# Windowed attention, projection, layer normalisation and sign-weight feed-forward on eight cores

A Trainium2 kernel in raw Bass for eight cores, and a series of changes to it. Each change is traced through the code, then its result is given.

Each core handles 1024 tokens and their halo: five engine programs run in one block, and semaphores order them. The tensor engine first transposes the normalised input and forms V. It then runs 64 attention steps in a software pipeline in which the vector engine masks scores, the scalar engine takes exponentials, the GpSimd engine adds the bias and normalises, and the sync queue transposes the probabilities by DMA. A tail of slots follows: projection blocks rotate over the PSUM banks and are evacuated by the vector engine, and the normalised rows go through `xnb` back into `attnT`. The feed-forward blocks then multiply `attnT` by the sign weights in `Wf`. `bank_mm` counts finished blocks and `evacd` counts evacuations, so a bank is reused only after it has been read.

## The inputs

The reference program's inputs, by name, type and shape, before any split over the cores:

~~~text
L0_attn_x: float32 [1, 8192, 2048]
L0_attn_qkv_w: float32 [6144, 2048]
L0_attn_proj_w: float32 [2048, 2048]
L0_attn_proj_b: float32 [2048]
L0_ffn_weight: float32 [2048, 2048]
L0_ffn_gamma: float32 [2048]
L0_ffn_beta: float32 [2048]
L0_ffn_ln_weight: float32 [2048]
L0_ffn_ln_bias: float32 [2048]
~~~

## The kernel

This version passes the check below. Parts that the changes do not touch are left out, as marked.

~~~python
import numpy as np
import ml_dtypes
import concourse.bass as bass
import concourse.mybir as mybir
from concourse.bass_utils import run_bass_kernel_spmd
F32 = mybir.dt.float32
BF16 = mybir.dt.bfloat16
FP8 = mybir.dt.float8e4
U8 = mybir.dt.uint8
AF = mybir.ActivationFunctionType
ALU = mybir.AluOpType
AX = mybir.AxisListType
D = 2048
HD = 64
NCORES = 8
OWN = 1024
HALO = 8
NT = 8
TOK = OWN + 2 * HALO
KWIN = 144
KG = 347
SW = NT * KWIN
PSTEP = 5 * 128
NEG = -1.0e30
EPS = 1e-5
SEQ = 8192
NB = 512
HALFW = 8 * NB
FULLW = 16 * NB
VROW = 8 * 128
V_ITEMS = ([(0, vt) for vt in range(8)] + [(0, 8)] + [(1, vt) for vt in range(8)]
           + [(2, vt) for vt in range(8)] + [(2, 8)] + [(3, vt) for vt in range(8)])
STEPS = 64
LAG_S = 3
LAG_T = LAG_S + 4
QUERIES = 2 * KWIN
ACT_APPLIES = (0, 5, 7)
LEAD = 1
FFN0 = 1 + NT - LEAD
SLOTS = FFN0 + NT
NBANK = 8
HS = 1024
ATT_STRIPS = 27
class Count:
    def __init__(self, nc, name):
        self.sem = nc.alloc_semaphore(name)
        self.n = 0
    def on(self, inst):
        self.n += 1
        inst.then_inc(self.sem, 1)
        return self.n
def build_program():
    nc = bass.Bass("TRN2", target_bir_lowering=False)
    x_hbm = nc.dram_tensor("x_shard", [OWN + 2 * HALO, D], F32, kind="ExternalInput").ap()
    qk_strips = nc.dram_tensor("qk_strips", [32, 128, 16, 128], F32, kind="ExternalInput").ap()
    v_w = nc.dram_tensor("v_w", [4, 128, FULLW], F32, kind="ExternalInput").ap()
    proj_wt = nc.dram_tensor("proj_wt", [4, 128, FULLW], F32, kind="ExternalInput").ap()
    ffn_wt = nc.dram_tensor("ffn_wt", [D, D], F32, kind="ExternalInput").ap()
    bias_bc = nc.dram_tensor("bias_bc", [3, 128, D], F32, kind="ExternalInput").ap()
    lnwb_bc = nc.dram_tensor("lnwb_bc", [2, 128, D], BF16, kind="ExternalInput").ap()
    masks = nc.dram_tensor("masks", [2, 128, SW], BF16, kind="ExternalInput").ap()
    ident_in = nc.dram_tensor("ident", [128, 128], BF16, kind="ExternalInput").ap()
    y_hbm = nc.dram_tensor("y_scratch", [OWN, D], F32, kind="Internal").ap()
    sc_scr = nc.dram_tensor("sc_scr", [1], F32, kind="Internal").ap()
    out_hbm = nc.dram_tensor("out", [OWN, D], F32, kind="ExternalOutput").ap()
    def sem(name):
        return nc.alloc_semaphore(name)
# ... lines 68 to 76 left out
    nc.alloc_sbuf_tensor("arena", [128, at_f + size_f - nc.sbuf_base], U8)
    def place(name, cols, dtype, at, rows=128):
        return nc.alloc_sbuf_tensor_at(name, [rows, cols], dtype, offset=at)
# ... lines 80 to 102 left out
    VTOK = place("VTOK", 16 * VROW, BF16, at_v)
# ... lines 104 to 110 left out
    QT = place("QT", 2 * OWN, BF16, at_f + 51840)
# ... lines 112 to 122 left out
    xnb = place("xnb", 2 * D, BF16, at_f + 57344)
    gam = place("gam", D, F32, at_wp)
    bet = place("bet", D, F32, at_wp + 8192)
    fbuf = place("fbuf", 3 * D, F32, at_wp + 16384)
    ybuf = place("ybuf", 2 * D, F32, at_wp + 40960)
    attnT3 = attnT[:].rearrange("p (k c) -> p k c", c=OWN)
    lnT3 = lnT[:].rearrange("p (k c) -> p k c", c=TOK)
    VTOK4 = VTOK[:].rearrange("p (h t c) -> p h t c", t=8, c=128)
    Vt4 = Vt[:].rearrange("p (h s c) -> p h s c", s=4, c=128)
    banks = [nc.alloc_psum_tensor(f"bank{i}", [128, NB], F32) for i in range(8)]
    vbanks = banks[0:4]
    tpx = [banks[4][:].bitcast(BF16), banks[5][:].bitcast(BF16)]
    qkbanks = banks[0:3]
    sbanks = banks[3:5]
    obank = banks[6]
    mbanks = [banks[7], banks[2], banks[0], banks[1], banks[3], banks[4], banks[5], banks[6]]
    ident_in_sem = sem("ident_in")
    consts = sem("consts")
    var_ready = sem("x_var_ready")
    padded = sem("padded")
    x_in = [sem(f"x_in{u}") for u in range(9)]
    rstd_ready = sem("x_rstd_ready")
    applied_v = sem("x_applied_v")
    applied_s = sem("x_applied_s")
    half_tx = sem("x_half_transposed")
# ... lines 148 to 157 left out
    def xs(u):
        slot = (u - 1) % 5
        if u == 0:
            return xhalo[:]
        return xbuf[:, slot * D:(slot + 1) * D] if slot < 3 else (xbuf3 if slot == 3 else xbuf4)[:]
    def x_rows(u):
        return 2 * HALO if u == 0 else 128
    def x_applied(u):
        count = len([i for i in range(u + 1) if (i in ACT_APPLIES) == (u in ACT_APPLIES)])
        return (applied_s if u in ACT_APPLIES else applied_v), count
    def ls(u):
        return lnbf[:, u % 2 * D:(u % 2 + 1) * D]
    def mvc(u, i, n=1):
        return mv[:, 4 * u + i:4 * u + i + n]
    def x_evac(u, half):
        src = tpx[half].rearrange("p (k c) -> p k c", c=128)
        parts = [(0, 0, 8), (8, 8 + OWN, 8)] if u == 0 else [(0, 8 + 128 * (u - 1), 128)]
        return [(lnT3[:, half * 8:(half + 1) * 8, do:do + wd], src[:, :, so:so + wd]) for so, do, wd in parts]
    def v_evac(n):
        ng, vt = V_ITEMS[n]
        return (VTOK4[:, 4 * ng:4 * ng + 4, vt, :], vbanks[n % 4][:].rearrange("p (h c) -> p h c", c=128))
    def v_end(ng, b, h2):
        p0 = 32 * (2 * (b % 2) + h2)
        return Vt4[p0:p0 + 16, 4 * ng:4 * ng + 4, b // 2, 64 * h2:64 * h2 + 64]
    def v_by_dve(n):
        return V_ITEMS[n][1] == 8 or n % 2 == 0
    def v_evacuated(n):
        count = len([i for i in range(n + 1) if v_by_dve(i) == v_by_dve(n)])
        return (v_evv if v_by_dve(n) else v_evs), count
# ... lines 187 to 193 left out
    k_evs = sem("k_evacuated_s")
    mask_in = [sem("maskm_in"), sem("maskb_in")]
    score_mm = sem("score_mm")
    masked = sem("masked")
    biased = sem("biased")
    maxed = sem("maxed")
    exped = sem("exped")
    recip = sem("recip")
    normed = sem("normed")
    p_tr = [sem("p_transposed0"), sem("p_transposed1")]
    p_ev = sem("p_evacuated")
    o_mm = sem("o_mm")
    o_evv = sem("o_evacuated_v")
    o_evs = sem("o_evacuated_s")
    fw_in = [sem("f_w_in0"), sem("f_w_in1")]
    signed = sem("f_signed")
    amaxed = sem("f_amaxed")
    def step(g):
        return 0 <= g < STEPS
    def wslot(n):
        return wbf[:, (n % 4) * D:(n % 4 + 1) * D]
    def qt(ph):
        return QT[:, (ph % 2) * OWN:(ph % 2 + 1) * OWN]
    def ktz(ph):
        return KTz[:, (ph % 2) * 2 * TOK:(ph % 2 + 1) * 2 * TOK].rearrange("p (h c) -> p h c", c=TOK)
    def ts(g):
        return tstrip[:, (g % 3) * 4 * KWIN:(g % 3 + 1) * 4 * KWIN]
    def ts3(g):
        return ts(g).rearrange("p (u c) -> p u c", c=KWIN)
    def pu(g):
        return pstrip[:, (g % 2) * PSTEP:(g % 2) * PSTEP + 512].rearrange("p (u c) -> p u c", c=128)
    def p_ends(g):
        return pstrip[:, (g % 2) * PSTEP + 512:(g % 2 + 1) * PSTEP]
    def p_all(g):
        return pstrip[:, (g % 2) * PSTEP:(g % 2 + 1) * PSTEP]
    def pt(g):
        return ptbuf[:, (g % 2) * PSTEP:(g % 2 + 1) * PSTEP]
    def pt_end(g, i):
        return ptail[64 * i:64 * i + 64, (g % 2) * 64 + 32 * i:(g % 2) * 64 + 32 * i + 32].rearrange(
            "p (h c) -> p h c", c=16)
    def window(mask_, g, i):
        b = 2 * (g % 4) + i
        return mask_[:, b * KWIN:(b + 1) * KWIN][:, None, :].broadcast_to([128, 2, KWIN])
    def neg_max(g):
        return soft[:, (g % 4) * 12:(g % 4) * 12 + 4]
    def total(g):
        return soft[:, (g % 4) * 12 + 4:(g % 4) * 12 + 8]
    def rtotal(g):
        return soft[:, (g % 4) * 12 + 8:(g % 4) * 12 + 12]
    def done_groups(G, half):
        return [n for n in range(5 * STEPS // 4) if step(G) and (16 * n + 15) // 10 == 2 * G + half]
    def o_out(g, h2):
        ph, i = divmod(g, 4)
        return (attnT[h2 * 64:h2 * 64 + 64, ph * OWN + 256 * i:ph * OWN + 256 * i + 256]
                .rearrange("p (b c) -> p b c", c=128),
                obank[h2 * 64:h2 * 64 + 64, :].rearrange("p (b h c) -> p b h c", h=2, c=128)[:, :, h2, :])
    def fw_strip(i):
        return ffn_wt[(i // 2) * 128:(i // 2 + 1) * 128, (i % 2) * HS:(i % 2 + 1) * HS]
    def fw_slot(i):
        return fwstage[:, (i % 2) * HS:(i % 2 + 1) * HS]
    def fw_sign(i):
        return Wf[:, (i // 2) * 2 * VROW + (i % 2) * HS:(i // 2) * 2 * VROW + (i % 2 + 1) * HS]
    def att_strip(G):
        kc, odd = divmod(G - 11, 4)
        i = 2 * kc + odd // 2
        return i if kc >= 0 and odd % 2 == 0 and i < ATT_STRIPS else None
# ... lines 260 to 268 left out
    gb_in = [sem("gam_in"), sem("bet_in")]
    bank_mm = sem("t_bank_mm")
    evacd = sem("t_evacd")
    xre_in = sem("t_xre_in")
    a_sq = sem("t_a_sq")
    a_var = sem("t_a_var")
    a_rstd = sem("t_a_rstd")
    y_var = sem("t_y_var")
    y_rstd = sem("t_y_rstd")
    f_var = sem("t_f_var")
    f_rstd = sem("t_f_rstd")
    y_made = sem("t_y_made")
    y_out = sem("t_y_out")
    y_sq = sem("t_y_sq")
    xn_made = sem("t_xn_made")
    xn_tr = [sem(f"t_xn_transposed{j}") for j in range(NT)]
    col_max = sem("t_col_max")
    all_max = sem("t_all_max")
    max_out = sem("t_max_out")
    max_in = sem("t_max_in")
    y_in = [sem("t_y_in0"), sem("t_y_in1")]
    f_made = sem("t_f_made")
    last_made = sem("t_last_made")
    last_sq = sem("t_last_sq")
    last_y = sem("t_last_y")
# ... lines 294 to 303 left out
    def sc(t_, i, n=1):
        return tst[:, t_ * 16 + i:t_ * 16 + i + n]
    def at(t_):
        return abuf[:, (t_ % 3) * D:(t_ % 3 + 1) * D]
    def xb(t_):
        return xnb[:, (t_ % 2) * D:(t_ % 2 + 1) * D]
    def ft(t_):
        return fbuf[:, (t_ % 3) * D:(t_ % 3 + 1) * D]
    def yt(t_):
        return ybuf[:, (t_ % 2) * D:(t_ % 2 + 1) * D]
    def bank(i):
        return mbanks[i % NBANK][:]
    def block(ap, ng):
        return ap[:, ng * NB:(ng + 1) * NB]
    def tail_strips(s):
        return range(ATT_STRIPS + 3 * (s - 1), min(32, ATT_STRIPS + 3 * s)) if s >= 1 else range(0)
    def job(j):
        return 0 <= j < NT
    with nc.Block() as blk:
        @blk.sync
        def _(q):
            q.dma_start(out=xhalo[0:8, :], in_=x_hbm[0:8, :]).then_inc(x_in[0], 16)
            q.dma_start(out=xhalo[8:16, :], in_=x_hbm[OWN + HALO:OWN + 2 * HALO, :]).then_inc(x_in[0], 16)
            q.dma_start(out=ident[:], in_=ident_in).then_inc(ident_in_sem, 16)
            q.wait_ge(*x_applied(7))
            q.wait_ge(*x_applied(8))
            q.dma_start(out=maskm[:], in_=masks[0]).then_inc(mask_in[0], 16)
            q.dma_start(out=maskb[:], in_=masks[1]).then_inc(mask_in[1], 16)
            q.dma_start(out=projb[:], in_=bias_bc[0]).then_inc(projb_in, 16)
            for i in range(2):
                q.dma_start(out=fw_slot(i), in_=fw_strip(i)).then_inc(fw_in[i % 2], 16)
            for g in range(STEPS):
                q.wait_ge(normed, g + 1)
                if g >= 2:
                    q.wait_ge(o_mm, g - 1)
                q.dma_start_transpose(out=pt(g).rearrange("p (u c) -> p u c", c=128), in_=p_all(g)).then_inc(p_tr[g % 2], 16)
            for i in range(ATT_STRIPS + 2, 32):
                q.wait_ge(signed, i - 1)
                q.wait_ge(amaxed, i - 1)
                q.dma_start(out=fw_slot(i), in_=fw_strip(i)).then_inc(fw_in[i % 2], 16)
            def turn(j):
                q.wait_ge(xn_made, j + 1)
                q.dma_start_transpose(out=attnT3[:, :, 128 * j:128 * j + 128], in_=xb(j)).then_inc(xn_tr[j], 16)
            def load_y(t_):
                q.wait_ge(y_out, 16 * (t_ + 1))
                if t_ >= 2:
                    q.wait_ge(out_made, t_ - 1)
                q.dma_start(out=yt(t_), in_=y_hbm[128 * t_:128 * t_ + 128, :]).then_inc(y_in[t_ % 2], 16)
            turn(0)
            turn(1)
            q.wait_ge(all_max, 1)
            q.dma_start(out=sc_scr[None, :], in_=srow[:]).then_inc(max_out, 16)
            q.wait_ge(max_out, 16)
            q.dma_start(out=scalev[:], in_=sc_scr[None, :].to_broadcast((128, 1))).then_inc(max_in, 16)
            for j in range(2, 6):
                turn(j)
            q.wait_ge(bank_mm, gidx[("p", NT - 1, 3)] + 1)
            q.dma_start(out=gam[:], in_=bias_bc[1]).then_inc(gb_in[0], 16)
            q.dma_start(out=bet[:], in_=bias_bc[2]).then_inc(gb_in[1], 16)
            load_y(0)
            load_y(1)
            turn(6)
            turn(7)
            for t_ in range(2, NT):
                load_y(t_)
            for ng in range(4):
                q.wait_ge(out_made, NT + ng)
                q.dma_start(out=block(out_hbm[OWN - 128:OWN, :], ng), in_=block(ft(NT - 1), ng)).then_inc(last_out, 16)
            q.wait_ge(last_out, 64)
        @blk.gpsimd
        def _(g_):
            def load_x(u):
                if u >= 6:
                    g_.wait_ge(*x_applied(u - 5))
                g_.dma_start(out=xs(u), in_=x_hbm[HALO + 128 * (u - 1):HALO + 128 * u, :]).then_inc(x_in[u], 16)
            def load_quarter(i):
                c0 = i * 4 * NB
                g_.dma_start(out=vwbf[:, c0:c0 + 4 * NB], in_=v_w[0][:, c0:c0 + 4 * NB]).then_inc(vq_in[i], 16)
            def load_v(ng):
                g_.dma_start(out=vwbf[:, (ng % 2) * FULLW:(ng % 2 + 1) * FULLW], in_=v_w[ng]
                             ).then_inc(vw_in[ng - 1], 16)
            def load_strip(n):
                if n >= 4:
                    g_.wait_ge(group_mm, 5 * (n // 2 - 1))
                g_.dma_start(out=wslot(n), in_=qk_strips[n // 2 + 16 * (n % 2)].rearrange("p k c -> p (k c)")
                             ).then_inc(qk_in[n % 4], 16)
            def load_proj(ng):
                g_.dma_start(out=Wp[:, ng * FULLW:(ng + 1) * FULLW], in_=proj_wt[ng]).then_inc(wp_in[ng], 16)
            def bias(g, i):
                g_.wait_ge(masked, 2 * g + i + 1)
                g_.tensor_add(ts3(g)[:, 2 * i:2 * i + 2, :], ts3(g)[:, 2 * i:2 * i + 2, :],
                              window(maskb, g, i)).then_inc(biased, 1)
# ... lines 396 to 431 left out
            for G in range(STEPS + LAG_T):
                g, r_ = G - LAG_S, G - LAG_S - 2
                if step(G) and G % 4 in (1, 2) and 1 <= G // 4 < 15:
                    load_strip(2 * (G // 4 + 1) + G % 4 - 1)
                if G == STEPS:
                    g_.wait_ge(group_mm, 5 * STEPS // 4)
                    load_proj(2)
                    load_proj(3)
                    g_.dma_start(out=xre[:], in_=x_hbm[HALO:HALO + 128, :]).then_inc(xre_in, 16)
                    g_.dma_start(out=lnw[:], in_=lnwb_bc[0]).then_inc(lnp_in[0], 16)
                    g_.dma_start(out=lnb[:], in_=lnwb_bc[1]).then_inc(lnp_in[1], 16)
                if step(r_):
                    g_.wait_ge(recip, r_ + 1)
                    if r_ >= 2:
                        g_.wait_ge(p_tr[r_ % 2], 16 * (r_ // 2))
                    g_.tensor_mul(p_ends(r_).rearrange("p (u c) -> p u c", c=32)[:, :, 0:16], ts3(r_)[:, :, 128:KWIN],
                                  rtotal(r_)[:, :, None].broadcast_to([128, 4, 16]))
                    g_.tensor_mul(pu(r_), ts3(r_)[:, :, 0:128],
                                  rtotal(r_)[:, :, None].broadcast_to([128, 4, 128])).then_inc(normed, 1)
                if step(g):
                    bias(g, 0)
                    bias(g, 1)
            for s_ in range(1, SLOTS + 1):
                if s_ == 4:
                    g_.wait_ge(col_max, 1)
                    g_.tensor_reduce(srow[0:1, :], colmax[:], axis=AX.C, op=ALU.max).then_inc(all_max, 1)
                j = s_ - 1
                if job(j):
                    g_.wait_ge(y_made, j + 1)
                    if j:
# ... lines 462 to 473 left out
        def _(t):
            def x_transposes(u):
                t.wait_ge(*x_applied(u))
                rows = x_rows(u)
                for half in range(2):
                    if u:
                        t.wait_ge(tx_v if half == 0 else tx_s, u)
                    for k8 in range(8):
                        kc = half * 8 + k8
                        last = t.transpose(tpx[half][:, k8 * 128:k8 * 128 + rows],
                                           ls(u)[0:rows, kc * 128:(kc + 1) * 128], ident[0:rows, 0:rows])
                    last.then_inc(half_tx, 1)
            def v_bank_free(n):
                if n >= 4:
                    t.wait_ge(*v_evacuated(n - 4))
            def v_part(n, i):
                v_tile(n, 4 * i, 4 * i + 4)
            def v_tile(n, k0, k1):
                ng, vt = V_ITEMS[n]
                if k0 == 0:
                    if vt == 0 and ng:
                        t.wait_ge(vw_in[ng - 1], 16)
                    t.wait_ge(tx_v, min(vt + 1, 8) + 1)
                    t.wait_ge(tx_s, min(vt + 1, 8) + 1)
                    v_bank_free(n)
                if n == 0:
                    t.wait_ge(vq_in[k0 // 4], 16)
                for kc in range(k0, k1):
                    last = t.matmul(vbanks[n % 4][:], lnT[:, kc * TOK + 128 * vt:kc * TOK + 128 * vt + 128],
                                    vwbf[:, (ng % 2) * FULLW + kc * NB:(ng % 2) * FULLW + (kc + 1) * NB],
                                    start=(kc == 0), stop=(kc == 15))
                if k1 == 16:
                    last.then_inc(tile_mm, 1)
            def v_halos(n):
                ng = V_ITEMS[n][0]
                t.wait_ge(vw_in[ng], 16)
                t.wait_ge(tx_v, 9)
                t.wait_ge(tx_s, 9)
                v_bank_free(n)
                for k8 in range(8):
                    for q in range(4):
                        kc = q // 2 * 8 + k8
                        last = t.matmul(vbanks[n % 4][32 * q:32 * q + 2 * HALO, :],
                                        lnT[:, kc * TOK + OWN:kc * TOK + OWN + 2 * HALO],
                                        vwbf[:, (q % 2) * FULLW + kc * NB:(q % 2) * FULLW + (kc + 1) * NB],
                                        start=(k8 == 0), stop=(k8 == 7))
                last.then_inc(tile_mm, 1)
            def qk(n0, n1):
                for n in range(n0, n1):
# ... lines 523 to 541 left out
                    if kc == 15:
                        last.then_inc(group_mm, 1)
            def scores(g, i):
                ph, b = g // 4, 2 * (g % 4) + i
                t.wait_ge(q_ev, 2 * ph + b // 4 + 1)
                t.wait_ge(k_evv, 3 * ph + (128 * b + KWIN - 1) // KG + 1)
                t.wait_ge(k_evs, 3 * ph + (128 * b + KWIN - 1) // KG + 1)
                if 2 * g + i >= 2:
                    t.wait_ge(masked, 2 * g + i - 1)
                elif i == 0:
                    t.wait_ge(*v_evacuated(31))
                t.matmul(sbanks[i][:, 0:QUERIES], qt(ph)[:, 128 * b:128 * b + 128],
                         ktz(ph)[:, :, 128 * b:128 * b + KWIN], start=True, stop=True).then_inc(score_mm, 1)
            def values(g):
                ph = g // 4
                t.wait_ge(p_ev, g + 1)
                if g == 0:
                    t.wait_ge(vt_made, 56)
                else:
                    t.wait_ge(o_evv, g)
                    t.wait_ge(o_evs, g)
                for i in range(2):
                    t.matmul(obank[:, i * 256:i * 256 + 256], VTOK4[:, ph, 2 * (g % 4) + i, :],
                             pt(g)[:, i * 256:i * 256 + 256], start=(i == 0), stop=False)
                last = t.matmul(obank[:].rearrange("p (u c) -> p u c", c=128)[:, :, 112:128], Vt4[:, ph, g % 4, :],
                                ptail[:, (g % 2) * 64:(g % 2) * 64 + 64], start=False, stop=True)
                last.then_inc(o_mm, 1)
            def tail_mm(i, k0, k1):
                stage, t_, ng = order[i]
                for kc in range(k0, k1):
                    if i < 6 and kc in (0, 14, 15):
                        t.wait_ge(o_evv, 4 * max(kc + 1, 14))
                        t.wait_ge(o_evs, 4 * max(kc + 1, 14))
                    if kc == 0:
                        if stage == "p" and t_ < 3:
                            t.wait_ge(wp_in[ng], 16)
                        if i >= NBANK:
                            t.wait_ge(evacd, i - NBANK + 1)
                        elif i == 1 or i == 3:
                            t.wait_ge(k_evv, 45 + k_through[i + 1])
                            t.wait_ge(k_evs, 45 + k_through[i + 1])
                        elif i == 2:
                            t.wait_ge(q_ev, 32)
                        elif i == 7:
                            t.wait_ge(o_evv, STEPS)
                            t.wait_ge(o_evs, STEPS)
                        elif i == 4 or i == 5:
                            t.wait_ge(masked, 2 * STEPS + i - 5)
                    rhs = (Wp[:, (ng * 16 + kc) * NB:(ng * 16 + kc + 1) * NB] if stage == "p"
                           else Wf[:, kc * 2 * VROW + ng * NB:kc * 2 * VROW + (ng + 1) * NB])
                    last = t.matmul(bank(i), attnT[:, kc * OWN + 128 * t_:kc * OWN + 128 * t_ + 128], rhs,
                                    start=(kc == 0), stop=(kc == 15))
                if k1 == 16:
                    last.then_inc(bank_mm, 1)
            t.wait_ge(ident_in_sem, 16)
            x_transposes(0)
            x_transposes(1)
            x_transposes(2)
# ... lines 600 to 630 left out
            v_part(6, 3)
            v_part(7, 1)
            v_part(7, 2)
            v_part(7, 3)
            for n in range(8, len(V_ITEMS)):
                if V_ITEMS[n][1] == 8:
                    v_halos(n)
                else:
                    v_tile(n, 0, 16)
            t.wait_ge(padded, 3)
            for G in range(STEPS + LAG_T):
                g, h = G - LAG_S, G - LAG_T
                def between(part):
                    if step(G):
                        qk(20 * G + 5 * part, 20 * G + 5 * part + 5)
                    else:
                        p = 4 * (G - STEPS) + part
                        for i, kc in early[p * 84 // (4 * LAG_T):(p + 1) * 84 // (4 * LAG_T)]:
                            tail_mm(i, kc, kc + 1)
                between(0)
                if step(g):
# ... lines 652 to 659 left out
            for i in range(6):
                tail_mm(i, 14, 16)
            for i in range(6, len(lead)):
                tail_mm(i, 0, 16)
            for s_ in range(1, SLOTS):
                stage, t_ = ("p", s_ - 1 + LEAD) if s_ < FFN0 else ("f", s_ - FFN0)
                if s_ == FFN0:
                    t.wait_ge(signed, 32)
                if stage == "f":
                    t.wait_ge(xn_tr[t_], 16)
                for ng in range(4):
                    if gidx[(stage, t_, ng)] >= len(lead):
                        tail_mm(gidx[(stage, t_, ng)], 0, 16)
        @blk.scalar
        def _(s):
            def x_copy(u):
                s.wait_ge(half_tx, 2 * u + 2)
                for dst, src in x_evac(u, 1):
                    last = s.copy(dst, src)
                last.then_inc(tx_s, 1)
            def v_copy(n):
                s.wait_ge(tile_mm, n + 1)
                if V_ITEMS[n][1] == 8:
                    if n > 8:
                        s.wait_ge(*v_evacuated(8))
                    for i in range(2):
                        s.copy(vhal[32 * i:32 * i + 2 * HALO, :],
                               vbanks[n % 4][64 + 32 * i:64 + 32 * i + 2 * HALO, :]).then_inc(v_half, 1)
                    return
                dst, src = v_evac(n)
                s.copy(dst, src).then_inc(v_evs, 1)
            def k_copy(gg):
                ph, gi = divmod(gg, 5)
                is_k, c0, wd = groups[gi]
                if is_k:
                    s.wait_ge(group_mm, gg + 1)
                    if ph >= 2:
                        s.wait_ge(score_mm, 8 * (ph - 1))
                    s.copy(ktz(ph)[64:128, 1, c0:c0 + wd], qkbanks[gg % 3][64:128, 0:wd]).then_inc(k_evs, 1)
            def sign(i):
                if i < ATT_STRIPS:
                    s.wait_ge(o_mm, 4 * (i // 2 + 1))
                s.wait_ge(fw_in[i % 2], 16 * (i // 2 + 1))
                s.activation(fw_sign(i), fw_slot(i), AF.Sign, saturate=False).then_inc(signed, 1)
            def rstd(dst, src, n, ready, eps, scale=1.0):
                s.wait_ge(ready, n)
                s.wait_ge(s_own.sem, s_own.on(s.activation(dst, src, AF.Ln, bias=eps[:], scale=scale)))
                return s.activation(dst, dst, AF.Exp, scale=-0.5)
            def x_rstd(u):
                rstd(mvc(u, 2), mvc(u, 1), u + 1, var_ready, epsv).then_inc(rstd_ready, 1)
# ... lines 710 to 742 left out
            v_copy(5)
            x_copy(8)
            v_copy(7)
            for n in range(8, len(V_ITEMS)):
                if n % 2 or V_ITEMS[n][1] == 8:
                    v_copy(n)
            for G in range(STEPS + LAG_T + 1):
                m, h, o = G - LAG_S - 1, G - LAG_T, G - LAG_T - 1
                if step(h):
                    s.wait_ge(p_tr[h % 2], 16 * (h // 2 + 1))
                    if h >= 2:
                        s.wait_ge(o_mm, h - 1)
                    for i in range(2):
                        last = s.copy(pt_end(h, i), pt(h)[64 * i:64 * i + 64, 624:640][:, None, :].broadcast_to([64, 2, 16]))
                    last.then_inc(p_ev, 1)
                if step(o):
                    s.wait_ge(o_mm, o + 1)
                    dst, src = o_out(o, 1)
                    s.copy(dst, src).then_inc(o_evs, 1)
                for gg in done_groups(G - 1, 1):
                    k_copy(gg)
                if step(m):
                    s.wait_ge(maxed, m + 1)
                    for u in range(4):
                        last = s.activation(ts3(m)[:, u, :], ts3(m)[:, u, :], AF.Exp, bias=neg_max(m)[:, u:u + 1],
                                            accum_out=total(m)[:, u:u + 1])
                    last.then_inc(exped, 1)
                for gg in done_groups(G, 0):
                    k_copy(gg)
# ... lines 772 to 778 left out
            for s_ in range(1, SLOTS + 1):
                todo = list(tail_strips(s_))
                j, u = s_ - 1, s_ - FFN0 - 1
                if job(j):
                    s.wait_ge(evacd, gidx[("p", j, 3)] + 1)
                    if j:
                        s.wait_ge(y_sq, j)
# ... lines 786 to 814 left out
                    s.wait_ge(last_sq, 4)
                    s.wait_ge(f_var, NT)
                    s.wait_ge(s_own.sem, s_own.on(s.activation(fin[:, 11:12], fin[:, 7:8], AF.Ln, bias=fin[:, 12:13],
                                                              scale=1.0 / D)))
                    s.activation(fin[:, 11:12], fin[:, 11:12], AF.Exp, scale=-0.5).then_inc(f_rstd, 1)
                    s.wait_ge(last_mean, 1)
                    for ng in (2, 3):
                        s.activation(block(ft(u), ng), block(ft(u), ng), AF.Identity,
                                     bias=fin[:, 13:14]).then_inc(last_centred, 1)
                if job(j):
                    s.wait_ge(y_made, j + 1)
                    s.wait_ge(a_sq, j + 1)
                    if job(u):
                        s.wait_ge(f_sq, u + 1)
                    s.activation(junk[:], at(j), AF.Square, accum_out=sc(j, 10)).then_inc(y_sq, 1)
                    rstd(sc(j, 12), sc(j, 12), j + 1, y_var, eps2, 1.0 + EPS).then_inc(y_rstd, 1)
        @blk.vector
        def _(v):
            def then(inst):
                v.wait_ge(v_own.sem, v_own.on(inst))
            def x_stats(u):
                rows = x_rows(u)
                v.wait_ge(x_in[u], 32 if u == 0 else 16)
                for c in range(4):
                    done = v_own.on(v.bn_stats(bnst[0:rows, 24 * u + 6 * c:24 * u + 6 * c + 6],
                                               xs(u)[:, c * NB:(c + 1) * NB]))
                v.wait_ge(v_own.sem, done)
                if u not in ACT_APPLIES:
                    v.bn_aggr(mvc(u, 0, 2)[0:rows], bnst[0:rows, 24 * u:24 * u + 24]).then_inc(var_ready, 1)
                    return
                then(v.bn_aggr(mvc(u, 0, 2)[0:rows], bnst[0:rows, 24 * u:24 * u + 24]))
                v.tensor_scalar(mvc(u, 0)[0:rows], mvc(u, 0)[0:rows], -1.0, None, ALU.mult).then_inc(var_ready, 1)
            def x_apply(u):
                if u >= 2:
                    v.wait_ge(half_tx, 2 * (u - 2) + 2)
                v.wait_ge(rstd_ready, len([i for i in range(u + 1) if i not in ACT_APPLIES]))
                v.tensor_scalar(ls(u), xs(u), mvc(u, 0), mvc(u, 2), ALU.subtract, ALU.mult).then_inc(applied_v, 1)
            def x_copy(u):
                v.wait_ge(half_tx, 2 * u + 1)
                for dst, src in x_evac(u, 0):
                    last = v.tensor_copy(dst, src)
                last.then_inc(tx_v, 1)
            def v_copy(n):
                ng, vt = V_ITEMS[n]
                v.wait_ge(tile_mm, n + 1)
                if vt == 8:
                    v.wait_ge(vt_clear, 1)
                    for i in range(2):
                        v.wait_ge(v_half, 2 * (n // 16) + i + 1)
                        rows = slice(32 * i, 32 * i + 2 * HALO)
                        for h2 in range(2):
                            cols = slice(64 * h2, 64 * h2 + 64)
                            last = v.tensor_add(v_end(ng + i, 7, h2),
                                                vbanks[n % 4][rows, :].rearrange("p (h c) -> p h c", c=128)[:, :, cols],
                                                vhal[rows, :].rearrange("p (h c) -> p h c", c=128)[:, :, cols])
                    last.then_inc(v_evv, 1)
                    return
                dst, src = v_evac(n)
                v.tensor_copy(dst, src).then_inc(v_evv, 1)
            def mask(g, i):
                if i == 0 and g >= 3:
                    v.wait_ge(normed, g - 2)
                v.wait_ge(score_mm, 2 * g + i + 1)
                v.tensor_mul(ts3(g)[:, 2 * i:2 * i + 2, :], sbanks[i][:, 0:QUERIES].rearrange("p (h c) -> p h c", c=KWIN),
                             window(maskm, g, i)).then_inc(masked, 1)
            def qk_copy(gg):
                ph, gi = divmod(gg, 5)
                is_k, c0, wd = groups[gi]
                v.wait_ge(group_mm, gg + 1)
                if ph >= 2:
                    v.wait_ge(score_mm, 8 * (ph - 1))
                if is_k:
                    v.tensor_copy(ktz(ph)[0:64, 0, c0:c0 + wd], qkbanks[gg % 3][0:64, 0:wd]).then_inc(k_evv, 1)
                else:
                    v.tensor_copy(qt(ph)[:, c0 - 8:c0 - 8 + wd], qkbanks[gg % 3][:, 0:wd]).then_inc(q_ev, 1)
            def amax(i):
                v.wait_ge(fw_in[i % 2], 16 * (i // 2 + 1))
                v.reduce_max(amaxc[:, i:i + 1], fw_slot(i), axis=AX.X,
                             apply_absolute_value=True).then_inc(amaxed, 1)
# ... lines 894 to 923 left out
            v_copy(6)
            v.memset(KTz[:], 0.0).then_inc(padded, 1)
            v.memset(pstrip[:], 0.0).then_inc(padded, 1)
            v.memset(ptail[:], 0.0).then_inc(padded, 1)
            for n in range(8, len(V_ITEMS)):
                if v_by_dve(n):
                    v_copy(n)
            v.wait_ge(padded, 3)
            v.wait_ge(mask_in[0], 16)
            for G in range(STEPS + LAG_T + 1):
                g, m, r_, h = G - LAG_S, G - LAG_S - 1, G - LAG_S - 2, G - LAG_T - 1
                if step(r_):
                    v.wait_ge(exped, r_ + 1)
                    v.reciprocal(rtotal(r_), total(r_)).then_inc(recip, 1)
                for gg in done_groups(G - 1, 1):
                    qk_copy(gg)
                if step(h):
                    v.wait_ge(o_mm, h + 1)
                    dst, src = o_out(h, 0)
                    v.tensor_copy(dst, src).then_inc(o_evv, 1)
                if step(g):
                    mask(g, 0)
# ... lines 946 to 954 left out
            def evac(t_, ng):
                i = gidx[("p", t_, ng)]
                v.wait_ge(bank_mm, i + 1)
                v.scalar_tensor_tensor(at(t_)[:, ng * NB:(ng + 1) * NB], bank(i), 1.0,
                                       projb[:, ng * NB:(ng + 1) * NB], ALU.mult, ALU.add,
                                       accum_out=sc(t_, ng)).then_inc(evacd, 1)
            def evac_ffn(t_, ng):
                i = gidx[("f", t_, ng)]
                if ng == 0 and t_ >= 3:
                    v.wait_ge(out_done[t_ % 3], 16 * (t_ // 3))
                v.wait_ge(bank_mm, i + 1)
                v.tensor_mul(ft(t_)[:, ng * NB:(ng + 1) * NB], bank(i),
                             gam[:, ng * NB:(ng + 1) * NB]).then_inc(evacd, 1)
            def stats_of(total_, squares, mean, var, sq_sem, n, var_sem):
                then(v.tensor_scalar(mean, total_, 1.0 / D, None, ALU.mult))
                then(v.tensor_mul(total_, mean, mean))
                v.wait_ge(sq_sem, n)
                v.tensor_scalar(var, squares, 1.0 / D, total_, ALU.mult, ALU.subtract).then_inc(var_sem, 1)
# ... lines 973 to 977 left out
            for s_ in range(1, SLOTS + 1):
                j, c, u, p = s_ - 1, s_ - 2, s_ - FFN0, s_ - FFN0 - 1
                def take(ng):
                    if s_ < FFN0:
                        if ng == 0 and s_ >= 3:
                            v.wait_ge(y_out, 16 * (s_ - 2))
                        if ("p", s_, ng) not in lead:
                            evac(s_, ng)
                    elif s_ < SLOTS:
                        evac_ffn(u, ng)
                    if u == NT - 1:
                        v.wait_ge(evacd, gidx[("f", u, ng)] + 1)
                        v.scalar_tensor_tensor(block(ft(u), ng), block(ft(u), ng), 1.0, block(bet, ng), ALU.mult, ALU.add,
                                               accum_out=fin[:, ng:ng + 1]).then_inc(last_made, 1)
                if s_ == 3:
                    v.wait_ge(amaxed, 32)
                    v.reduce_max(colmax[:], amaxc[:, 0:32], axis=AX.X).then_inc(col_max, 1)
                if job(c):
                    v.wait_ge(y_sq, c + 1)
                    then(v.scalar_tensor_tensor(ymid[:], at(c), sc(c, 11), lnw[:], ALU.subtract, ALU.mult))
                    v.wait_ge(y_rstd, c + 1)
                    if c >= 2:
                        v.wait_ge(xn_tr[c - 2], 16)
                    v.scalar_tensor_tensor(xb(c), ymid[:], sc(c, 12), lnb[:], ALU.mult, ALU.add).then_inc(xn_made, 1)
                if s_ == FFN0:
                    v.wait_ge(max_in, 16)
                    v.wait_ge(gb_in[0], 16)
                    then(v.tensor_scalar(gam[:], gam[:], scalev[:], None, ALU.mult))
                    v.wait_ge(gb_in[1], 16)
                if job(j):
                    v.wait_ge(evacd, gidx[("p", j, 3)] + 1)
                    then(v.reduce_sum(sc(j, 9), sc(j, 0, 4), axis=AX.X))
                    stats_of(sc(j, 9), sc(j, 4), sc(j, 5), sc(j, 6), a_sq, j + 1, a_var)
                for i in tail_strips(s_):
                    amax(i)
                take(0)
                if p == NT - 1:
# ... lines 1015 to 1023 left out
                    v.scalar_tensor_tensor(fin[:, 12:13], fin[:, 9:10], -1.0 / (D * D), fin[:, 10:11],
                                           ALU.mult, ALU.add).then_inc(f_var, 1)
                    v.tensor_scalar(fin[:, 13:14], fin[:, 8:9], -1.0 / D, None, ALU.mult).then_inc(last_mean, 1)
                    v.wait_ge(last_mean, 1)
                    v.wait_ge(last_sq, 4)
# ... lines 1029 to 1038 left out
                    continue
                if job(p):
                    v.wait_ge(f_made, p + 1)
                    stats_of(sc(p, 13), sc(p, 14), sc(p, 15), sc(p, 14), f_sq, p + 1, f_var)
                if job(j):
                    v.wait_ge(a_rstd, j + 1)
                    v.tensor_mul(sc(j, 8), sc(j, 5), sc(j, 7))
                    v.wait_ge(xre_in, 16 * (j + 1))
                    v.wait_ge(a_sq, j + 1)
                    v.scalar_tensor_tensor(at(j), at(j), sc(j, 7), xre[:], ALU.mult, ALU.add,
                                           accum_out=sc(j, 9)).then_inc(y_made, 1)
                if job(p):
                    v.wait_ge(f_rstd, p + 1)
                    then(v.tensor_mul(sc(p, 15), sc(p, 15), sc(p, 14)))
                    v.tensor_scalar(sc(p, 15), sc(p, 15), sc(p, 8), -1.0, ALU.add, ALU.mult).then_inc(f_bias, 1)
                take(1)
                take(2)
                if job(j):
                    v.wait_ge(y_made, j + 1)
                    stats_of(sc(j, 9), sc(j, 10), sc(j, 11), sc(j, 12), y_sq, j + 1, y_var)
                if job(p):
                    v.wait_ge(y_in[p % 2], 16 * (p // 2 + 1))
                    v.wait_ge(f_normed, p + 1)
                    v.tensor_add(ft(p), ft(p), yt(p)).then_inc(out_made, 1)
                take(3)
                if 0 <= u < NT - 1:
                    v.wait_ge(evacd, gidx[("f", u, 3)] + 1)
                    v.scalar_tensor_tensor(ft(u), ft(u), 1.0, bet[:], ALU.mult, ALU.add,
                                           accum_out=sc(u, 13)).then_inc(f_made, 1)
    return nc
_NC_CACHE = {}
def column_blocks(w):
    return np.ascontiguousarray(w.T.reshape(16, 128, 4, NB).transpose(2, 1, 0, 3).reshape(4, 128, FULLW))
# ... lines 1072 to 1125 left out
def kernel(**inputs):
    in_maps = _host_prep(**inputs)
    if "nc" not in _NC_CACHE:
        _NC_CACHE["nc"] = build_program()
    nc = _NC_CACHE["nc"]
    res = run_bass_kernel_spmd(nc, in_maps, core_ids=list(range(NCORES)))
    out = np.concatenate([np.asarray(res.results[c]["out"]) for c in range(NCORES)], axis=0)
    return out.reshape(1, SEQ, D).astype(np.float32)
~~~

## The check

Each version is built for the chip and then run in the instruction-level simulator with its race detector on. The run must end, and the outputs must be finite and agree with the reference within bounds. A version can fail by a data race (a PSUM bank conflict among them), a semaphore race, a deadlock, NaN or inf, wrong values, a read of memory that it has not written, or a refusal by the build. The simulator fills memory that was never written with NaN and refuses most reads of bytes that still belong to an earlier tile.

## Change 1, to the kernel above

~~~diff
--- before.py
+++ after.py
@@ -569,7 +569,7 @@
             def tail_mm(i, k0, k1):
                 stage, t_, ng = order[i]
                 for kc in range(k0, k1):
-                    if i < 6 and kc in (0, 14, 15):
+                    if i < 4 and kc in (0, 14, 15):
                         t.wait_ge(o_evv, 4 * max(kc + 1, 14))
                         t.wait_ge(o_evs, 4 * max(kc + 1, 14))
                     if kc == 0:
@@ -587,6 +587,8 @@
                             t.wait_ge(o_evs, STEPS)
                         elif i == 4 or i == 5:
                             t.wait_ge(masked, 2 * STEPS + i - 5)
+                        elif i == 6:
+                            t.wait_ge(p_ev, STEPS)
                     rhs = (Wp[:, (ng * 16 + kc) * NB:(ng * 16 + kc + 1) * NB] if stage == "p"
                            else Wf[:, kc * 2 * VROW + ng * NB:kc * 2 * VROW + (ng + 1) * NB])
                     last = t.matmul(bank(i), attnT[:, kc * OWN + 128 * t_:kc * OWN + 128 * t_ + 128], rhs,
~~~

In `tail_mm`, the waits on `o_evv` and `o_evs` at `kc` 0, 14 and 15 now cover blocks below 4 instead of 6, and block 6 gains a wait for `p_ev` to reach `STEPS`. Two things are to be checked: whether blocks 4 and 5 read `attnT` only after its evacuations, and whether `p_ev` reaches `STEPS` without needing block 6.

`o_out` writes phase `g // 4` of `attnT`, so 56 evacuations cover `kc` 0 to 13, 60 cover `kc` 14 and 64 cover `kc` 15. The `early` matmuls begin at `G` = 64. Block 4's `kc` 0 waits for `masked` at 127 and block 5's for 128, and those counts need the scores of step 63, which the same tensor queue issues at `G` = 66. The kernel above ends, so its first early matmul belongs to a block below 4, and it is that block's `kc` 0, which carries `start`. It still waits for 56. In `for i in range(6): tail_mm(i, 14, 16)` block 0 waits for 60 and 64 ahead of blocks 4 and 5 on one in-order stream. Their reads follow the evacuations.

`p_ev` rises once for each `h` from 0 to 63. The last copy waits for `p_tr[1]` at 512 and `o_mm` at 62, both from attention. `values(63)` itself waits for `p_ev` at 64, and its `o_mm` increment precedes the `o_evv` count of 64 that block 0 awaits. Block 6 comes later and finds 64 reached.

Verdict: it passes the check.

Result: the version passed the check.

## Change 2, to the kernel above

This one passes the check and is taken as given; a later change starts from it.

~~~diff
--- before.py
+++ after.py
@@ -38,7 +38,7 @@
 LEAD = 1
 FFN0 = 1 + NT - LEAD
 SLOTS = FFN0 + NT
-NBANK = 8
+NBANK = 6
 HS = 1024
 ATT_STRIPS = 27
 class Count:
@@ -135,7 +135,8 @@
     qkbanks = banks[0:3]
     sbanks = banks[3:5]
     obank = banks[6]
-    mbanks = [banks[7], banks[2], banks[0], banks[1], banks[3], banks[4], banks[5], banks[6]]
+    mbanks = [banks[7], banks[2], banks[0], banks[1], banks[3], banks[4]]
+    tpe = [banks[5][:].bitcast(BF16), banks[6][:].bitcast(BF16)]
     ident_in_sem = sem("ident_in")
     consts = sem("consts")
     var_ready = sem("x_var_ready")
@@ -281,7 +282,9 @@
     y_out = sem("t_y_out")
     y_sq = sem("t_y_sq")
     xn_made = sem("t_xn_made")
-    xn_tr = [sem(f"t_xn_transposed{j}") for j in range(NT)]
+    half_tr = sem("t_half_transposed")
+    tev_v = sem("t_tr_evac_v")
+    tev_s = sem("t_tr_evac_s")
     col_max = sem("t_col_max")
     all_max = sem("t_all_max")
     max_out = sem("t_max_out")
@@ -313,12 +316,17 @@
         return ybuf[:, (t_ % 2) * D:(t_ % 2 + 1) * D]
     def bank(i):
         return mbanks[i % NBANK][:]
+    def halfT(t_, half):
+        return (attnT3[:, half * 8:(half + 1) * 8, 128 * t_:128 * t_ + 128],
+                tpe[half].rearrange("p (k c) -> p k c", c=128))
     def block(ap, ng):
         return ap[:, ng * NB:(ng + 1) * NB]
     def tail_strips(s):
         return range(ATT_STRIPS + 3 * (s - 1), min(32, ATT_STRIPS + 3 * s)) if s >= 1 else range(0)
     def job(j):
         return 0 <= j < NT
+    def turned(s):
+        return s - 3 if job(s - 3) else None
     with nc.Block() as blk:
         @blk.sync
         def _(q):
@@ -341,31 +349,18 @@
                 q.wait_ge(signed, i - 1)
                 q.wait_ge(amaxed, i - 1)
                 q.dma_start(out=fw_slot(i), in_=fw_strip(i)).then_inc(fw_in[i % 2], 16)
-            def turn(j):
-                q.wait_ge(xn_made, j + 1)
-                q.dma_start_transpose(out=attnT3[:, :, 128 * j:128 * j + 128], in_=xb(j)).then_inc(xn_tr[j], 16)
-            def load_y(t_):
+            q.wait_ge(all_max, 1)
+            q.dma_start(out=sc_scr[None, :], in_=srow[:]).then_inc(max_out, 16)
+            q.wait_ge(max_out, 16)
+            q.dma_start(out=scalev[:], in_=sc_scr[None, :].to_broadcast((128, 1))).then_inc(max_in, 16)
+            q.wait_ge(bank_mm, gidx[("p", NT - 1, 3)] + 1)
+            q.dma_start(out=gam[:], in_=bias_bc[1]).then_inc(gb_in[0], 16)
+            q.dma_start(out=bet[:], in_=bias_bc[2]).then_inc(gb_in[1], 16)
+            for t_ in range(NT):
                 q.wait_ge(y_out, 16 * (t_ + 1))
                 if t_ >= 2:
                     q.wait_ge(out_made, t_ - 1)
                 q.dma_start(out=yt(t_), in_=y_hbm[128 * t_:128 * t_ + 128, :]).then_inc(y_in[t_ % 2], 16)
-            turn(0)
-            turn(1)
-            q.wait_ge(all_max, 1)
-            q.dma_start(out=sc_scr[None, :], in_=srow[:]).then_inc(max_out, 16)
-            q.wait_ge(max_out, 16)
-            q.dma_start(out=scalev[:], in_=sc_scr[None, :].to_broadcast((128, 1))).then_inc(max_in, 16)
-            for j in range(2, 6):
-                turn(j)
-            q.wait_ge(bank_mm, gidx[("p", NT - 1, 3)] + 1)
-            q.dma_start(out=gam[:], in_=bias_bc[1]).then_inc(gb_in[0], 16)
-            q.dma_start(out=bet[:], in_=bias_bc[2]).then_inc(gb_in[1], 16)
-            load_y(0)
-            load_y(1)
-            turn(6)
-            turn(7)
-            for t_ in range(2, NT):
-                load_y(t_)
             for ng in range(4):
                 q.wait_ge(out_made, NT + ng)
                 q.dma_start(out=block(out_hbm[OWN - 128:OWN, :], ng), in_=block(ft(NT - 1), ng)).then_inc(last_out, 16)
@@ -666,10 +661,22 @@
                 if s_ == FFN0:
                     t.wait_ge(signed, 32)
                 if stage == "f":
-                    t.wait_ge(xn_tr[t_], 16)
+                    t.wait_ge(tev_v, t_ + 1)
+                    t.wait_ge(tev_s, t_ + 1)
                 for ng in range(4):
                     if gidx[(stage, t_, ng)] >= len(lead):
                         tail_mm(gidx[(stage, t_, ng)], 0, 16)
+                    j = turned(s_)
+                    if ng == 0 and j is not None:
+                        t.wait_ge(xn_made, j + 1)
+                        for half in range(2):
+                            if j:
+                                t.wait_ge(tev_v if half == 0 else tev_s, j)
+                            for k8 in range(8):
+                                kc = half * 8 + k8
+                                last = t.transpose(tpe[half][:, k8 * 128:(k8 + 1) * 128],
+                                                   xb(j)[:, kc * 128:(kc + 1) * 128], ident[:])
+                            last.then_inc(half_tr, 1)
         @blk.scalar
         def _(s):
             def x_copy(u):
@@ -821,6 +828,10 @@
                     for ng in (2, 3):
                         s.activation(block(ft(u), ng), block(ft(u), ng), AF.Identity,
                                      bias=fin[:, 13:14]).then_inc(last_centred, 1)
+                if turned(s_) is not None:
+                    s.wait_ge(half_tr, 2 * turned(s_) + 2)
+                    dst, src = halfT(turned(s_), 1)
+                    s.copy(dst, src).then_inc(tev_s, 1)
                 if job(j):
                     s.wait_ge(y_made, j + 1)
                     s.wait_ge(a_sq, j + 1)
@@ -997,7 +1008,7 @@
                     then(v.scalar_tensor_tensor(ymid[:], at(c), sc(c, 11), lnw[:], ALU.subtract, ALU.mult))
                     v.wait_ge(y_rstd, c + 1)
                     if c >= 2:
-                        v.wait_ge(xn_tr[c - 2], 16)
+                        v.wait_ge(half_tr, 2 * (c - 2) + 2)
                     v.scalar_tensor_tensor(xb(c), ymid[:], sc(c, 12), lnb[:], ALU.mult, ALU.add).then_inc(xn_made, 1)
                 if s_ == FFN0:
                     v.wait_ge(max_in, 16)
@@ -1051,6 +1062,10 @@
                     v.wait_ge(f_rstd, p + 1)
                     then(v.tensor_mul(sc(p, 15), sc(p, 15), sc(p, 14)))
                     v.tensor_scalar(sc(p, 15), sc(p, 15), sc(p, 8), -1.0, ALU.add, ALU.mult).then_inc(f_bias, 1)
+                if turned(s_) is not None:
+                    v.wait_ge(half_tr, 2 * turned(s_) + 1)
+                    dst, src = halfT(turned(s_), 0)
+                    v.tensor_copy(dst, src).then_inc(tev_v, 1)
                 take(1)
                 take(2)
                 if job(j):
~~~

## Change 3, to the kernel above

~~~diff
--- before.py
+++ after.py
@@ -200,7 +200,7 @@
     exped = sem("exped")
     recip = sem("recip")
     normed = sem("normed")
-    p_tr = [sem("p_transposed0"), sem("p_transposed1")]
+    p_tr = sem("p_transposed")
     p_ev = sem("p_evacuated")
     o_mm = sem("o_mm")
     o_evv = sem("o_evacuated_v")
@@ -281,7 +281,7 @@
     y_out = sem("t_y_out")
     y_sq = sem("t_y_sq")
     xn_made = sem("t_xn_made")
-    xn_tr = [sem(f"t_xn_transposed{j}") for j in range(NT)]
+    xn_tr = sem("t_xn_transposed")
     col_max = sem("t_col_max")
     all_max = sem("t_all_max")
     max_out = sem("t_max_out")
@@ -336,14 +336,14 @@
                 q.wait_ge(normed, g + 1)
                 if g >= 2:
                     q.wait_ge(o_mm, g - 1)
-                q.dma_start_transpose(out=pt(g).rearrange("p (u c) -> p u c", c=128), in_=p_all(g)).then_inc(p_tr[g % 2], 16)
+                q.dma_start_transpose(out=pt(g).rearrange("p (u c) -> p u c", c=128), in_=p_all(g)).then_inc(p_tr, 16)
             for i in range(ATT_STRIPS + 2, 32):
                 q.wait_ge(signed, i - 1)
                 q.wait_ge(amaxed, i - 1)
                 q.dma_start(out=fw_slot(i), in_=fw_strip(i)).then_inc(fw_in[i % 2], 16)
             def turn(j):
                 q.wait_ge(xn_made, j + 1)
-                q.dma_start_transpose(out=attnT3[:, :, 128 * j:128 * j + 128], in_=xb(j)).then_inc(xn_tr[j], 16)
+                q.dma_start_transpose(out=attnT3[:, :, 128 * j:128 * j + 128], in_=xb(j)).then_inc(xn_tr, 16)
             def load_y(t_):
                 q.wait_ge(y_out, 16 * (t_ + 1))
                 if t_ >= 2:
@@ -443,7 +443,7 @@
                 if step(r_):
                     g_.wait_ge(recip, r_ + 1)
                     if r_ >= 2:
-                        g_.wait_ge(p_tr[r_ % 2], 16 * (r_ // 2))
+                        g_.wait_ge(p_tr, 16 * (r_ - 1))
                     g_.tensor_mul(p_ends(r_).rearrange("p (u c) -> p u c", c=32)[:, :, 0:16], ts3(r_)[:, :, 128:KWIN],
                                   rtotal(r_)[:, :, None].broadcast_to([128, 4, 16]))
                     g_.tensor_mul(pu(r_), ts3(r_)[:, :, 0:128],
@@ -666,7 +666,7 @@
                 if s_ == FFN0:
                     t.wait_ge(signed, 32)
                 if stage == "f":
-                    t.wait_ge(xn_tr[t_], 16)
+                    t.wait_ge(xn_tr, 16 * (t_ + 1))
                 for ng in range(4):
                     if gidx[(stage, t_, ng)] >= len(lead):
                         tail_mm(gidx[(stage, t_, ng)], 0, 16)
@@ -749,7 +749,7 @@
             for G in range(STEPS + LAG_T + 1):
                 m, h, o = G - LAG_S - 1, G - LAG_T, G - LAG_T - 1
                 if step(h):
-                    s.wait_ge(p_tr[h % 2], 16 * (h // 2 + 1))
+                    s.wait_ge(p_tr, 16 * (h + 1))
                     if h >= 2:
                         s.wait_ge(o_mm, h - 1)
                     for i in range(2):
@@ -997,7 +997,7 @@
                     then(v.scalar_tensor_tensor(ymid[:], at(c), sc(c, 11), lnw[:], ALU.subtract, ALU.mult))
                     v.wait_ge(y_rstd, c + 1)
                     if c >= 2:
-                        v.wait_ge(xn_tr[c - 2], 16)
+                        v.wait_ge(xn_tr, 16 * (c - 1))
                     v.scalar_tensor_tensor(xb(c), ymid[:], sc(c, 12), lnb[:], ALU.mult, ALU.add).then_inc(xn_made, 1)
                 if s_ == FFN0:
                     v.wait_ge(max_in, 16)
~~~

The two `p_tr` semaphores become one and the `NT` `xn_tr` semaphores become one, with waits on cumulative counts. Two things are to be checked: whether `p_tr` at `16 * (h + 1)` means that transpose `h` has fully landed in `ptbuf`, and whether `xn_tr` at `16 * (t_ + 1)` means that the transpose of `xb(t_)` has fully landed in `attnT`.

The sync queue issues transposes 0 and 1 after `normed` reaches 1 and 2. It waits for `o_mm` only from `g >= 2`, and the GpSimd engine looks at `p_tr` only from `r_ >= 2`. Nothing therefore holds transpose 1 back until the scalar engine's wait for `h` = 0 has passed, so both can be in flight, each adding 16 to the one `p_tr`. The DMA page of the Trainium skill says that the SDMA engines add their shares separately and that completion is not FIFO per issuing engine. Twelve increments from transpose 0 and four from transpose 1 make 16 while part of `pt(0)` is unwritten. The wait can be met by either transfer, which is a semaphore race, and on a chip the copies into `pt_end(0, i)` can read stale bytes.

`turn(0)` and `turn(1)` wait only for `xn_made` at 1 and 2. When the vector engine waits for `xn_tr` at 16 with `c` = 2, it has already raised `xn_made` to 2, so the same mixture arises, and 16 does not show that `xb(0)` has landed in `attnT`. This second fault lies in the tail, so `p_tr` is met first.

Verdict: it fails with a semaphore race.

Result: the version failed with a semaphore race.

~~~text
SemaphoreRace: Activation (I-5693) waits for semaphore $149 p_transposed >= 16, which can be met by SP (I-105) (incremented it to 16) and also by SP (I-107) (incremented it to 32): on hardware the wait may pass after either.
~~~

## Change 4, on top of change 2

This one passes the check and is taken as given; later changes start from it.

~~~diff
--- before.py
+++ after.py
@@ -577,10 +577,7 @@
                             t.wait_ge(k_evs, 45 + k_through[i + 1])
                         elif i == 2:
                             t.wait_ge(q_ev, 32)
-                        elif i == 7:
-                            t.wait_ge(o_evv, STEPS)
-                            t.wait_ge(o_evs, STEPS)
-                        elif i == 4 or i == 5:
+                        elif i >= 4:
                             t.wait_ge(masked, 2 * STEPS + i - 5)
                     rhs = (Wp[:, (ng * 16 + kc) * NB:(ng * 16 + kc + 1) * NB] if stage == "p"
                            else Wf[:, kc * 2 * VROW + ng * NB:kc * 2 * VROW + (ng + 1) * NB])
~~~

## Change 5, on top of change 4

~~~diff
--- before.py
+++ after.py
@@ -825,10 +825,6 @@
                     for ng in (2, 3):
                         s.activation(block(ft(u), ng), block(ft(u), ng), AF.Identity,
                                      bias=fin[:, 13:14]).then_inc(last_centred, 1)
-                if turned(s_) is not None:
-                    s.wait_ge(half_tr, 2 * turned(s_) + 2)
-                    dst, src = halfT(turned(s_), 1)
-                    s.copy(dst, src).then_inc(tev_s, 1)
                 if job(j):
                     s.wait_ge(y_made, j + 1)
                     s.wait_ge(a_sq, j + 1)
~~~

The scalar engine's wait on `half_tr` and its copy of `halfT(turned(s_), 1)`, which increments `tev_s`, are removed from the tail loop. Two things are to be checked: whether the upper eight `kc` blocks of `attnT` hold the transposed `xnb` when the "f" matmuls read them, and whether the tensor engine's waits on `tev_s` can be met.

`halfT(t_, 1)` names `kc` 8 to 15 of `attnT`, and the removed scalar copy moved `tpe[1]` there. Without it those columns keep the attention output, which the matmuls of stage "f" would multiply. That is a fault of values, but stage "f" starts in slot 8, and a wait on `tev_s` stands earlier.

In slot 3 `j` is 0, `if j:` skips the waits, and `half_tr` reaches 2. The vector copy brings `tev_v` to 1. In slot 4 the tensor engine runs block 16, finds `tev_v` at 1, transposes half 0 of `j` = 1 and brings `half_tr` to 3. Half 1 then waits for `tev_s` at 1, and the copy that carried `.then_inc(tev_s, 1)` is gone, so it stays 0. The vector engine passes its `half_tr` wait at 3, copies, and in `take(1)` waits for `bank_mm` at 18, which block 17 gives behind the stuck wait. The scalar engine waits for `y_var` at 4, raised after `take(2)`. The GpSimd engine waits for `y_made` at 5 from vector slot 5, and the sync queue for `bank_mm` at 32. The run deadlocks.

Verdict: it deadlocks.

Result: the version deadlocked.

~~~text
DeadlockException: Deadlock detected!
simulate(): machine quiescent with 5 timeline(s) still parked — deadlock:
  Core 0: PE is stuck at I-4759 (EventSemaphore, just before kernel.py:674): t_tr_evac_s (Sem184) is 0 and must be >= 1. Nothing found on this core adds to it.
  Core 0: ACT is stuck at I-6873 (EventSemaphore, just before kernel.py:710): t_y_var (Sem174) is 3 and must be >= 4. DVE I-8321 (TensorScalarPtr, kernel.py:976) would add 1, but comes 10 instructions after I-8311, where DVE is stuck; 4 more instructions would add to it.
  Core 0: PL is stuck at I-1046 (EventSemaphore, just before kernel.py:458): t_y_made (Sem178) is 4 and must be >= 5. DVE I-8346 (TensorScalarPtr, kernel.py:1052) would add 1, but comes 35 instructions after I-8311, where DVE is stuck; 3 more instructions would add to it.
[cut]
~~~
